# A change to a kernel

A Trainium2 kernel in Tile for eight cores. Each change is traced through the code before it is run; then its result is given, and at the end why.

## The inputs

From the reference program:

~~~python
kernel_name = 'mk_xattn_ffn_d1_seqx_r4_647808'
~~~

The reference program's inputs, by name, type and shape, before any split over the cores:

~~~text
x: bfloat16 [64, 128, 256]
ctx_1024: bfloat16 [64, 128, 256]
L0_xattn_igate_w: bfloat16 [8, 768]
L0_xattn_igate_b: bfloat16 [8]
L0_xattn_fgate_w: bfloat16 [8, 768]
L0_xattn_fgate_b: bfloat16 [8]
L0_xattn_ln_scale: bfloat16 [256]
L0_ffn_w1: bfloat16 [1024, 256]
L0_ffn_conv_w: bfloat16 [1024, 1, 3]
L0_ffn_conv_b: bfloat16 [1024]
L0_ffn_w2: bfloat16 [256, 1024]
~~~

## The kernel

This version passes the check below.

~~~python
import math
import ml_dtypes
import numpy as np
from concourse import bass, mybir
from concourse.libnrt import PhysicalAddress
from concourse.replica_groups import get_dma_mask_from_physical, logical_to_physical_core_id
AX = ("core_a", "core_b", "hbm")
BF = mybir.dt.bfloat16
F32 = mybir.dt.float32
F16 = mybir.dt.float16
I16 = mybir.dt.int16
ALU = mybir.AluOpType
ACT = mybir.ActivationFunctionType
AXL = mybir.AxisListType
ET = mybir.EngineType
NB = 8
GB = 4
FB = 2
NP = NB // FB
NH = 8
DH = 32
D = 256
HID = 1024
MAGIC = 1536.0
def input_shard_spec():
    return {"x": (AX, None, None), "ctx_1024": (AX, None, None)}
def _merge(*gens):
    todo = []
    for order, chunks in enumerate(gens):
        for i, c in enumerate(chunks):
            todo.append(((i + 0.5) / len(chunks), order, c))
    for _, _, c in sorted(todo, key=lambda t: (t[0], t[1])):
        c()
def kernel(tc, ins, outs):
    nc = tc.nc
    V, S, G, T = nc.vector, nc.scalar, nc.gpsimd, nc.tensor
    x, ctx, out = ins["x"], ins["ctx_1024"], outs[0]
    bf = ml_dtypes.bfloat16
    r = np.arange(128)
    head = np.array([4 * (n % 2) + 2 * (n // 4) + (n // 2) % 2 for n in range(NH)])
    maskh = (r[:, None] % 8 == head[None, :]).astype(np.float32)
    negm = np.where(r[:, None] <= r[None, :], 0.0, -1e30)
    cls = (r // 8) % 4
    c_b = nc.inline_tensor(np.concatenate([np.eye(128), maskh, negm], 1).astype(bf))
    abc = np.stack([cls == 3, cls < 2, (cls == 2) * 1.0 - (cls == 3) * 1.0, cls == 1, (cls > 1) * -1.0, (cls == 0) * 1.0 - (cls == 1) * 1.0], 1)
    c_f = nc.inline_tensor(np.concatenate([np.eye(128), abc], 1).astype(np.float32))
    c_h = nc.inline_tensor(np.eye(128, dtype=np.float16))
    cpool = tc.tile_pool(name="const", bufs=1)
    wpool = tc.tile_pool(name="work", bufs=2)
    ppool = tc.tile_pool(name="psum", bufs=2, space=bass.MemoryType.PSUM)
    dpool = tc.tile_pool(name="dram", bufs=1, space=bass.MemoryType.DRAM)
    with cpool as cp, wpool as wp, ppool as pp, dpool as dp:
        def aux(shape, dt, name):
            return pp.tile(shape, dt, name=name, tag="aux", bufs=2)
        cbt = cp.tile([128, 264], BF, name="cbt")
        cft = cp.tile([128, 134], F32, name="cft")
        idh = cp.tile([128, 128], F16, name="idh")
        idb, mskh, neg = cbt[:, 0:128], cbt[:, 128:136], cbt[:, 136:264]
        idf = cft[:, 0:128]
        alp, bet, gam, alp2, bet2, gam2 = (cft[:, 128 + i:129 + i] for i in range(6))
        xs = [cp.tile([128, FB, D], BF, name=f"xs{g}") for g in range(NP)]
        cx = [cp.tile([128, FB, D], BF, name=f"cx{g}") for g in range(NP)]
        xr = x[:, :, :].rearrange("b p d -> p b d")
        cr = ctx[:, :, :].rearrange("b p d -> p b d")
        wgr = cp.tile([64, 768], BF, name="wgr")
        gbr = cp.tile([128, 2], BF, name="gbr")
        w1s = cp.tile([128, 8, D], BF, name="w1s")
        w2s = cp.tile([128, 2, HID], BF, name="w2s")
        cbb = cp.tile([128, 8], BF, name="cbb")
        lnb = cp.tile([128, D], BF, name="lnb")
        cwd = dp.tile([3, HID], BF, name="cwd")
        cwb = cp.tile([128, 3, HID], BF, name="cwb")
        ld = nc.sync.dma_start
        def load_pair(g):
            ld(out=xs[g][:], in_=xr[:, g * FB:(g + 1) * FB])
            ld(out=cx[g][:], in_=cr[:, g * FB:(g + 1) * FB])
        load_pair(0)
        ld(out=cbt[:], in_=c_b[:, :])
        for i, nm in enumerate(("igate", "fgate")):
            src = ins[f"L0_xattn_{nm}_w"][:, :].unsqueeze(0).to_broadcast([4, 8, 768])
            ld(out=wgr[32 * i:32 * i + 32, :], in_=src)
        load_pair(1)
        for i, nm in enumerate(("igate", "fgate")):
            src = ins[f"L0_xattn_{nm}_b"][:].rearrange("(o n u) -> o n u", o=1, u=1).to_broadcast([16, 8, 1])
            ld(out=gbr[:, i:i + 1], in_=src)
        ld(out=cft[:], in_=c_f[:, :])
        ld(out=w1s[:], in_=ins["L0_ffn_w1"][:, :].rearrange("(m p) d -> p m d", p=128))
        ld(out=cwd[:], in_=ins["L0_ffn_conv_w"][:, :, :].rearrange("h o j -> (o j) h"))
        ld(out=idh[:], in_=c_h[:, :])
        load_pair(2)
        load_pair(3)
        ld(out=lnb[:], in_=ins["L0_xattn_ln_scale"][:].rearrange("(o n) -> o n", o=1).to_broadcast([128, D]))
        ld(out=cwb[:].rearrange("p j h -> p (j h)"), in_=cwd[:].rearrange("j h -> (j h)").rearrange("(o n) -> o n", o=1).to_broadcast([128, 3 * HID]))
        ld(out=cbb[:], in_=ins["L0_ffn_conv_b"][:].rearrange("(m p) -> p m", p=128))
        ld(out=w2s[:], in_=ins["L0_ffn_w2"][:, :].rearrange("(m p) d -> p m d", p=128))
        S.preload_act_table_set("natural_log_exp_and_others")
        ones = cp.tile([128, 128], BF, name="ones")
        G.memset(ones[:], 1.0)
        onesf = cp.tile([128, 128], F32, name="onesf")
        G.memset(onesf[:], 1.0)
        mhalf = cp.tile([128, 2], F32, name="mhalf")
        G.memset(mhalf[:], -0.5)
        lnc = cp.tile([128, 1], F32, name="lnc")
        G.memset(lnc[:], 0.5 * math.log(DH))
        mag = cp.tile([128, 1], F32, name="mag")
        G.memset(mag[:], -MAGIC)
        vaug = [cp.tile([128, FB, NH, DH + 1], BF, name=f"vaug{g}") for g in range(NP)]
        for t in vaug:
            G.memset(t[:, :, :, DH:DH + 1], 1.0)
        xqTs = [cp.tile([128, 2, FB, 130], BF, name=f"xqT{g}") for g in range(2)]
        for t in xqTs:
            G.memset(t[:, :, :, 0:1], 0.0)
            G.memset(t[:, :, :, 129:130], 0.0)
        cbf = cp.tile([128, 8], F32, name="cbf")
        wg = cp.tile([128, 6, 64], BF, name="wg")
        gbf = cp.tile([128, 2], F32, name="gbf")
        def gate_weights():
            pw = aux([128, 6, 64], BF, "pw")
            for k in range(6):
                T.transpose(pw[:, k], wgr[:, k * 128:(k + 1) * 128], idb[0:64, 0:64])
            S.copy(wg[:], pw[:])
            V.tensor_copy(gbf[:], gbr[:])
        qT = [cp.tile([128, FB, 2, 128], BF, name=f"qT{g}") for g in range(NP)]
        kT = [cp.tile([128, FB, 2, 128], BF, name=f"kT{g}") for g in range(NP)]
        lnq = {}
        def ln1(g):
            h = {}
            def ctxt():
                pt = pp.tile([128, FB, 2, 128], BF, name="pt", tag="mm")
                for f in range(FB):
                    for k in range(2):
                        T.transpose(pt[:, f, k], cx[g][:, f, k * 128:(k + 1) * 128], idb)
                S.copy(kT[g][:], pt[:])
            def stats():
                mv = wp.tile([128, FB, 2], F32, name="mv1")
                for f in range(FB):
                    st = wp.tile([128, 6], F32, name="st1")
                    V.bn_stats(st[:], xs[g][:, f])
                    V.bn_aggr(mv[:, f], st[:])
                rs = wp.tile([128, FB], F32, name="rs1")
                V.tensor_scalar(rs[:], mv[:, :, 1], 1e-5, None, op0=ALU.add)
                G.tensor_tensor(rs[:], rs[:], mhalf[:], op=ALU.pow)
                h["mv"], h["rs"] = mv, rs
            def apply():
                q = wp.tile([128, FB, D], BF, name="q")
                for f in range(FB):
                    V.tensor_scalar(q[:, f], xs[g][:, f], h["mv"][:, f, 0:1], h["rs"][:, f:f + 1], op0=ALU.subtract, op1=ALU.mult)
                pt = pp.tile([128, FB, 2, 128], BF, name="pt", tag="mm")
                for f in range(FB):
                    for k in range(2):
                        T.transpose(pt[:, f, k], q[:, f, k * 128:(k + 1) * 128], idb)
                S.copy(qT[g][:], pt[:])
            def va():
                G.tensor_copy(vaug[g][:, :, :, 0:DH], cx[g][:].rearrange("p f (h e) -> p f h e", h=NH))
            return [ctxt, stats, apply, va]
        Dm = [cp.tile([128, 2, 2, FB, 256], BF, name=f"Dm{g}") for g in range(NP)]
        en = [cp.tile([128, GB, NH], F32, name=f"en{g}") for g in range(2)]
        def gates(g):
            h = {}
            def c0():
                pz = aux([128, 2, 128], F32, "pz")
                for ty in (1, 0):
                    for k in range(6):
                        for bb in range(GB):
                            T.matmul(pz[32 * bb:32 * bb + 32, ty], lhsT=wg[:, k, 32 * ty:32 * ty + 32], rhs=(qT if k < 2 else kT)[g * 2 + bb // FB][:, bb % FB, k % 2], start=(k == 0), stop=(k == 5))
                ab = wp.tile([128, 128], F32, name="ab")
                S.activation(ab[:], pz[:, 1], ACT.Abs, bias=gbf[:, 1:2])
                S.activation(ab[:], ab[:], ACT.Exp, scale=-1.0)
                S.activation(ab[:], ab[:], ACT.Ln, bias=1.0)
                z0 = wp.tile([128, 128], F32, name="z0")
                V.tensor_scalar(z0[:], pz[:, 1], gbf[:, 1:2], 0.0, op0=ALU.add, op1=ALU.min)
                h.update(pz=pz, ab=ab, z0=z0)
            def c0b():
                pz, ab, z0 = h["pz"], h["ab"], h["z0"]
                cs = wp.tile([128, 128], F32, name="cs")
                V.tensor_tensor_scan(cs[:], z0[:], ab[:], 0.0, op0=ALU.add, op1=ALU.subtract)
                a = wp.tile([128, 128], F32, name="a")
                V.scalar_tensor_tensor(a[:], pz[:, 0], gbf[:, 0:1], cs[:], op0=ALU.add, op1=ALU.subtract)
                h.update(cs=cs, a=a)
            def c1():
                cs, a = h["cs"], h["a"]
                Mt = wp.tile([128, 128], F32, name="Mt")
                V.tensor_tensor_scan(Mt[:], a[:], a[:], -3.0e38, op0=ALU.max, op1=ALU.max)
                at = wp.tile([128, 128], F32, name="at")
                S.activation(at[:], a[:], ACT.Identity, scale=alp2, bias=bet2)
                mt = wp.tile([128, 128], F32, name="mt")
                S.activation(mt[:], Mt[:], ACT.Identity, scale=alp, bias=bet)
                Mh = wp.tile([128, 128], BF, name="Mh")
                V.tensor_copy(Mh[:], Mt[:])
                ah = wp.tile([128, 128], BF, name="ah")
                V.tensor_copy(ah[:], a[:])
                Rb = wp.tile([128, 1, 128], BF, name="Rb")
                V.scalar_tensor_tensor(Rb[:, 0], Mh[:], gam, mt[:], op0=ALU.mult, op1=ALU.add)
                Rms = []
                for hf in range(2):
                    Rm = wp.tile([128, NH // 2, 128], BF, name=f"Rm{hf}")
                    eng = V if hf == 0 else G
                    eng.tensor_tensor(Rm[:], Rb[:].to_broadcast([128, 4, 128]), mskh[:, 4 * hf:4 * hf + 4].unsqueeze(2).to_broadcast([128, 4, 128]), op=ALU.mult)
                    Rms.append(Rm)
                Lb = wp.tile([128, 128], BF, name="Lb")
                V.scalar_tensor_tensor(Lb[:], ah[:], gam2, at[:], op0=ALU.mult, op1=ALU.add)
                V.tensor_tensor(cs[:], cs[:], Mt[:], op=ALU.add)
                h.update(Rm=Rms, Lb=Lb)
            def c3():
                pm = aux([128, GB, NH], F32, "pm")
                T.matmul(pm[:], lhsT=h["cs"][:], rhs=idf.rearrange("p (b c h) -> p b c h", b=GB, c=4)[:, :, 0], start=True, stop=True)
                S.activation(en[g][:], pm[:], ACT.Exp, scale=-1.0, bias=lnc[:])
            def dm(u, hf):
                def run():
                    pd = pp.tile([128, 2, 512], F32, name="pd", tag="qk")
                    for f in range(FB):
                        T.matmul(pd[:, f], lhsT=idb, rhs=neg.unsqueeze(1).to_broadcast([128, 4, 128]), start=True, stop=False)
                    for f in range(FB):
                        p0 = 32 * (2 * u + f)
                        T.matmul(pd[:, f], lhsT=h["Lb"][p0:p0 + 32], rhs=h["Rm"][hf][p0:p0 + 32], start=False, stop=True)
                    S.activation(Dm[g * 2 + u][:, hf].rearrange("p i f s -> p f i s"), pd[:].rearrange("p f (i s) -> p f i s", i=2), ACT.Exp)
                return run
            return [c0, c0b, c1, dm(0, 0), dm(0, 1), c3, dm(1, 0), dm(1, 1)]
        mw, wts = {}, {}
        W1 = cp.tile([128, 2, 3, HID], BF, name="W1")
        W2 = cp.tile([128, 8, D], BF, name="W2")
        def wmean(nm, w):
            def run():
                junk = wp.tile([128, 2048], BF, name="junk", bufs=1)
                sa = cp.tile([128, 1], F32, name=f"sa{nm}")
                S.activation(junk[:], w[:].rearrange("p m d -> p (m d)"), ACT.Abs, accum_out=sa[:])
                mw[nm] = sa
            return run
        def wscale(nm):
            def run():
                sa = mw[nm]
                ps = aux([128, 1], F32, "ps")
                T.matmul(ps[:], lhsT=onesf[:], rhs=sa[:], start=True, stop=True)
                m_ = cp.tile([128, 1], F32, name=f"mw{nm}")
                V.tensor_scalar(m_[:], ps[:], 1.0 / (HID * D), 1e-5, op0=ALU.mult, op1=ALU.max)
                mr = cp.tile([128, 1], F32, name=f"mr{nm}")
                V.reciprocal(mr[:], m_[:])
                mw[nm] = (m_, mr)
            return run
        def wtern(nm, w):
            def run():
                wt = cp.tile([128, 2048], F16, name=f"wt{nm}")
                V.tensor_scalar(wt[:], w[:].rearrange("p m d -> p (m d)"), mw[nm][1][:], MAGIC, op0=ALU.mult, op1=ALU.add)
                V.tensor_scalar(wt[:], wt[:], MAGIC - 1.0, MAGIC + 1.0, op0=ALU.max, op1=ALU.min)
                wts[nm] = wt
            return run
        w1T = cp.tile([128, 2, HID], BF, name="w1T")
        def w1trans(k):
            def run():
                wt = wts["1"][:].rearrange("p (m d) -> p m d", m=8)
                pt = pp.tile([128, 8, 128], F16, name="ptw", tag="mm")
                for m in range(8):
                    T.transpose(pt[:, m], wt[:, m, k * 128:(k + 1) * 128], idh[:])
                V.tensor_scalar(w1T[:, k], pt[:].rearrange("p m h -> p (m h)"), -MAGIC, None, op0=ALU.add)
            return run
        def w1fold(k, j):
            def run():
                eng = V if j < 2 else G
                eng.tensor_tensor(W1[:, k, j], w1T[:, k], cwb[:, j], op=ALU.mult)
            return run
        def w2trans(half):
            def run():
                wt = wts["2"][:].rearrange("p (m d) -> p m d", m=2)
                pt = pp.tile([128, 4, 2, 128], F16, name="ptv", tag="mm")
                for kk in range(4):
                    k = half * 4 + kk
                    for m in range(2):
                        T.transpose(pt[:, kk, m], wt[:, m, k * 128:(k + 1) * 128], idh[:])
                S.activation(W2[:, half * 4:(half + 1) * 4], pt[:].rearrange("p k m d -> p k (m d)"), ACT.Identity, bias=mag[:])
            return run
        ys = [cp.tile([128, FB, D], BF, name=f"ys{g}") for g in range(NP)]
        x2s, mxs = {}, {}
        def attn(g):
            h = {}
            def qkm(hf):
                def run():
                    pq = pp.tile([128, 2, FB, 2, 128], F32, name="pq", tag="qk")
                    for f in range(FB):
                        for j in range(2):
                            for i2 in range(2):
                                p0 = 32 * (2 * hf + i2)
                                T.matmul(pq[:, i2, f, j], lhsT=kT[g][p0:p0 + 32, f, j], rhs=qT[g][p0:p0 + 32, f, j], start=True, stop=True)
                    h[hf] = pq
                return run
            def cm(hf):
                def run():
                    if hf == 0:
                        h["C"] = wp.tile([128, 2, 2, FB, 256], BF, name="C")
                    V.tensor_tensor(h["C"][:, hf].rearrange("p i f s -> p i (f s)"), h[hf][:].rearrange("p i f j s -> p i (f j s)"), Dm[g][:, hf].rearrange("p i f s -> p i (f s)"), op=ALU.mult)
                return run
            def num(f):
                def run():
                    if f == 0:
                        h["hS"] = wp.tile([128, FB, NH, DH], F32, name="hS")
                        h["sh"] = wp.tile([128, 2, FB], F32, name="sh")
                    b = g * FB + f
                    hS, sh = h["hS"], h["sh"]
                    pn = aux([128, NH, DH + 1], F32, "pn")
                    for n in range(NH):
                        i, j = n % 4, n // 4
                        T.matmul(pn[:, n], lhsT=h["C"][:, i // 2, i % 2, f, j * 128:(j + 1) * 128], rhs=vaug[g][:, f, n], start=True, stop=True)
                    den = wp.tile([128, NH, 1], F32, name="den")
                    V.scalar_tensor_tensor(den[:, :, 0], pn[:, :, DH], -1.0, en[b // GB][:, b % GB], op0=ALU.mult, op1=ALU.max)
                    V.tensor_tensor(den[:, :, 0], pn[:, :, DH], den[:, :, 0], op=ALU.max)
                    V.tensor_scalar(den[:, :, 0], den[:, :, 0], 1e-6 * math.sqrt(DH), None, op0=ALU.add)
                    V.reciprocal(den[:], den[:])
                    junk = wp.tile([128, D], BF, name="junk2")
                    V.tensor_tensor_reduce(hS[:, f], pn[:, :, 0:DH], den[:].to_broadcast([128, NH, DH]), 1.0, 0.0, ALU.mult, ALU.add, sh[:, 0, f:f + 1])
                    S.activation(junk[:], hS[:, f].rearrange("p h e -> p (h e)"), ACT.Square, accum_out=sh[:, 1, f:f + 1])
                return run
            def stat():
                h["r"], h["nmr"] = moments(h["sh"], True)
            def apply():
                t = wp.tile([128, FB, D], F32, name="t1")
                for f in range(FB):
                    S.activation(t[:, f], h["hS"][:, f].rearrange("p h e -> p (h e)"), ACT.Identity, scale=h["r"][:, f:f + 1], bias=h["nmr"][:, f:f + 1])
                    G.tensor_tensor(t[:, f], t[:, f], lnb[:], op=ALU.mult)
                h["t"] = t
            def resid():
                x2 = wp.tile([128, FB, D], F32, name="x2", bufs=4)
                mx = wp.tile([128, 4, FB], F32, name="mx")
                junk = wp.tile([128, D], BF, name="junk2")
                for f in range(FB):
                    V.tensor_tensor_reduce(x2[:, f], h["t"][:, f], xs[g][:, f], 1.0, -3.0e38, ALU.add, ALU.max, mx[:, 0, f:f + 1])
                    S.activation(junk[:], x2[:, f], ACT.Copy, accum_out=mx[:, 2, f:f + 1])
                    S.activation(junk[:], x2[:, f], ACT.Square, accum_out=mx[:, 3, f:f + 1])
                x2s[g], mxs[g] = x2, mx
            return [qkm(0), cm(0), qkm(1), cm(1), num(0), num(1), stat, apply, resid]
        def moments(s, full):
            nm = wp.tile([128, FB], F32, name="nm_")
            v = wp.tile([128, FB], F32, name="v_")
            q = wp.tile([128, FB], F32, name="q_")
            V.tensor_scalar(nm[:], s[:, 0], -1.0 / D, 0.0, op0=ALU.mult, op1=ALU.add)
            V.tensor_scalar(v[:], s[:, 1], 1.0 / D, 1e-5, op0=ALU.mult, op1=ALU.add)
            V.tensor_tensor(q[:], nm[:], nm[:], op=ALU.mult)
            V.tensor_tensor(v[:], v[:], q[:], op=ALU.subtract)
            rr = wp.tile([128, FB], F32, name="r_")
            G.tensor_tensor(rr[:], v[:], mhalf[:], op=ALU.pow)
            if full:
                V.tensor_tensor(nm[:], nm[:], rr[:], op=ALU.mult)
            return rr, nm
        def quant(g):
            h = {}
            def c0():
                V.tensor_reduce(mxs[g][:, 1], x2s[g][:], axis=AXL.X, op=ALU.min)
                h["r"], h["nm"] = moments(mxs[g][:, 2:4], False)
            def c1():
                mx, rr, nm = mxs[g], h["r"], h["nm"]
                d = wp.tile([128, 4, FB], F32, name="d_")
                V.tensor_tensor(d[:, 0], mx[:, 0], nm[:], op=ALU.add)
                V.scalar_tensor_tensor(d[:, 1], mx[:, 1], -1.0, nm[:], op0=ALU.mult, op1=ALU.subtract)
                V.tensor_tensor(d[:, 0], d[:, 0], d[:, 1], op=ALU.max)
                V.tensor_tensor(d[:, 0], d[:, 0], rr[:], op=ALU.mult)
                V.tensor_scalar(d[:, 0], d[:, 0], 1e-5, 1.0 / 127.0, op0=ALU.max, op1=ALU.mult)
                V.reciprocal(d[:, 1], d[:, 0])
                V.tensor_tensor(d[:, 1], d[:, 1], rr[:], op=ALU.mult)
                V.tensor_tensor(d[:, 2], nm[:], d[:, 1], op=ALU.mult)
                V.tensor_scalar(d[:, 2], d[:, 2], MAGIC, None, op0=ALU.add)
                V.tensor_scalar(d[:, 3], d[:, 0], mw["1"][0][:], None, op0=ALU.mult)
                h["d"] = d
            def c2():
                d = h["d"]
                ch = wp.tile([128, FB, D], F16, name="ch")
                xq = wp.tile([128, FB, D], BF, name="xq")
                for f in range(FB):
                    V.tensor_scalar(ch[:, f], x2s[g][:, f], d[:, 1, f:f + 1], d[:, 2, f:f + 1], op0=ALU.mult, op1=ALU.add)
                    G.tensor_scalar(xq[:, f], ch[:, f], -MAGIC, d[:, 3, f:f + 1], op0=ALU.add, op1=ALU.mult)
                h["xq"] = xq
            def c3():
                pt = aux([128, 2, FB, 128], BF, "ptq")
                for f in range(FB):
                    for k in range(2):
                        T.transpose(pt[:, k, f], h["xq"][:, f, k * 128:(k + 1) * 128], idb)
                S.copy(xqTs[g % 2][:, :, :, 1:129], pt[:])
            return [c0, c1, c2, c3]
        hss = {}
        def ffn1(g):
            def tile(m):
                def run():
                    if m == 0:
                        hss[g] = wp.tile([128, 8, FB * 128], BF, name="hs")
                    ph = pp.tile([128, FB * 128], F32, name="ph", tag="mm")
                    i = 0
                    for j in range(3):
                        for k in range(2):
                            T.matmul(ph[:], lhsT=W1[:, k, j, m * 128:(m + 1) * 128], rhs=xqTs[g % 2][:, k, :, j:j + 128], start=(i == 0), stop=(i == 5))
                            i += 1
                    S.activation(hss[g][:, m], ph[:], ACT.Silu, bias=cbf[:, m:m + 1])
                return run
            return [tile(m) for m in range(8)]
        def ffn2(g):
            h = {}
            def c0():
                hs = hss[g]
                ha = wp.tile([128, 8, FB * 128], I16, name="ha", bufs=1)
                V.tensor_scalar(ha[:], hs[:].bitcast(I16), 0x7FFF, None, op0=ALU.bitwise_and)
                h["hb"] = ha[:].bitcast(BF)
            def c1():
                hb = h["hb"]
                f1 = wp.tile([128, 4, FB * 128], BF, name="f1", bufs=1)
                V.tensor_tensor(f1[:], hb[:, 0:4], hb[:, 4:8], op=ALU.max)
                V.tensor_tensor(f1[:, 0:2], f1[:, 0:2], f1[:, 2:4], op=ALU.max)
                f3 = wp.tile([128, FB, 128], BF, name="f3")
                V.tensor_tensor(f3[:].rearrange("p f t -> p (f t)"), f1[:, 0], f1[:, 1], op=ALU.max)
                pf = aux([128, FB, 128], BF, "pf")
                for f in range(FB):
                    T.transpose(pf[:, f], f3[:, f], idb)
                h["pf"] = pf
            def c2():
                am = wp.tile([128, FB], F32, name="am2")
                V.tensor_reduce(am[:], h["pf"][:], axis=AXL.X, op=ALU.max)
                V.tensor_scalar(am[:], am[:], 1e-5, 1.0 / 127.0, op0=ALU.max, op1=ALU.mult)
                sb = wp.tile([128, FB, 1], BF, name="sb")
                with nc.allow_low_precision(reason="bf16 quantisation scale, the same one dequantises"):
                    V.reciprocal(sb[:, :, 0], am[:])
                dg = wp.tile([128, FB, 128], BF, name="dg")
                G.tensor_tensor(dg[:], idb.unsqueeze(1).to_broadcast([128, FB, 128]), sb[:].to_broadcast([128, FB, 128]), op=ALU.mult)
                iv = wp.tile([128, FB], F32, name="iv")
                V.reciprocal(iv[:], sb[:, :, 0])
                V.tensor_scalar(iv[:], iv[:], mw["2"][0][:], None, op0=ALU.mult)
                pb = aux([128, FB * 128], F32, "pb")
                T.matmul(pb[:], lhsT=ones[:], rhs=dg[:].rearrange("p f t -> p (f t)"), start=True, stop=True)
                sbc = wp.tile([128, 1, FB * 128], BF, name="sbc")
                S.copy(sbc[:, 0], pb[:])
                h.update(iv=iv, sbc=sbc)
            def c3():
                hi = wp.tile([128, 8, FB * 128], I16, name="hi", bufs=1)
                hq = wp.tile([128, 8, FB * 128], BF, name="hq")
                for u in range(2):
                    sl = slice(4 * u, 4 * u + 4)
                    V.tensor_tensor(hi[:, sl], hss[g][:, sl], h["sbc"][:].to_broadcast([128, 4, FB * 128]), op=ALU.mult)
                    if u == 0:
                        G.tensor_copy(hq[:, sl], hi[:, sl])
                    else:
                        S.copy(hq[:, sl], hi[:, sl])
                h["hq"] = hq
            def mm2(f):
                def run():
                    py = aux([128, D], F32, "py")
                    for k in range(8):
                        kk = (k + 4) % 8
                        T.matmul(py[:], lhsT=h["hq"][:, kk, f * 128:(f + 1) * 128], rhs=W2[:, kk], start=(k == 0), stop=(k == 7))
                    yt = wp.tile([128, D], F32, name="yt")
                    S.activation(yt[:], py[:], ACT.Copy, scale=h["iv"][:, f:f + 1])
                    G.tensor_tensor(ys[g][:, f], yt[:], x2s[g][:, f], op=ALU.add)
                    if f == FB - 1:
                        nc.sync.dma_start(out=out[g * FB:(g + 1) * FB].rearrange("b p d -> p b d"), in_=ys[g][:])
                return run
            return [c0, c1, c2, c3, mm2(0), mm2(1)]
        every = [cp.tile([128, 8, FB, D], BF, name=f"every{g}") for g in range(NP)]
        with tc.collective(replica_groups=[list(range(8))], shared_outs=[e[:] for e in every], sems=NP) as cc:
            def gather(g):
                def run():
                    for arm in tc.SwitchCoreId([ET.Pool, ET.SP], n=128):
                        rank = arm.logical % 8
                        root = logical_to_physical_core_id(arm.logical - rank, arm.node_id_4)
                        if rank == 0:
                            if g == 0:
                                cc.wait_entry_barrier(synchronizes=[e[:] for e in every])
                            n = sum(bin(get_dma_mask_from_physical(logical_to_physical_core_id(arm.logical + s, arm.node_id_4), root)).count("1") for s in range(1, 8))
                            cc.wait_inc(cc.sems[g], n, acquire=[every[g][:]])
                            for s in range(1, 8):
                                b0 = s * NB + g * FB
                                nc.sync.dma_start(out=out[b0:b0 + FB].rearrange("b p d -> p b d"), in_=every[g][:, s])
                        else:
                            pa = PhysicalAddress.from_phys(root, node_id=arm.node_id_4)
                            mask = get_dma_mask_from_physical(arm.pa.phys, root)
                            cc.remote_dma(every[g][:, rank], ys[g][:], remote_sem=cc.sems[g], pid=pa.pnc, routing_id=pa.rid, dma_engine_mask=mask)
                return run
            L, G0, A0, Q0 = [ln1(g) for g in range(NP)], gates(0), attn(0), quant(0)
            G1 = gates(1)
            with tc.manual_schedule():
                gate_weights()
                for c in (L[0][0], L[0][1], L[1][0], L[1][1], L[0][2], L[1][2], L[0][3], L[1][3]):
                    c()
                G0[0]()
                wmean("1", w1s)()
                G0[1]()
                G0[2]()
                wscale("1")()
                G0[3]()
                wtern("1", w1s)()
                G0[4]()
                G0[5]()
                A0[0]()
                A0[2]()
                w1trans(0)()
                A0[1]()
                A0[3]()
                A0[4]()
                w1trans(1)()
                A0[5]()
                G0[6]()
                L[2][0]()
                A0[6]()
                w1fold(0, 0)()
                w1fold(1, 0)()
                A0[7]()
                L[2][1]()
                G0[7]()
                A0[8]()
                L[3][0]()
                w1fold(0, 1)()
                Q0[0]()
                w1fold(1, 1)()
                L[2][2]()
                Q0[1]()
                L[3][1]()
                Q0[2]()
                L[3][2]()
                Q0[3]()
                w1fold(0, 2)()
                w1fold(1, 2)()
                L[2][3]()
                L[3][3]()
                V.tensor_copy(cbf[:], cbb[:])
                for c in G1:
                    c()
                wmean("2", w2s)()
                wscale("2")()
                wtern("2", w2s)()
            _merge([w2trans(0), w2trans(1)], attn(1))
            _merge(ffn1(0), quant(1), attn(2))
            _merge(ffn1(1), ffn2(0) + [gather(0)], quant(2), attn(3))
            _merge(ffn1(2), ffn2(1) + [gather(1)], quant(3))
            _merge(ffn1(3), ffn2(2) + [gather(2)])
            _merge(ffn2(3) + [gather(3)])
~~~

## The check

Each version is built for the chip and then run in the instruction-level simulator with its race detector on. The run must end, and the outputs must be finite and agree with the reference within bounds. A version can fail by a data race, a semaphore race, a deadlock, NaN or inf, wrong values, a read of memory that it has not written, or a refusal by the build. The simulator fills memory that was never written with NaN and refuses most reads of bytes that still belong to an earlier tile. Tile gives a tile its slot at its first write; tiles of one tag take their slots in the order in which the code first writes them, while other ready work may be reordered; a deadlock over slots is found when the kernel is built. The race detector takes semaphore waits and drains, with what follows from them, as order. Queue order serves between TensorE's matmuls and transposes, except in the row-tile case below; on another engine it does not order a compute instruction's write after an earlier compute instruction's read, whatever the distance. It also counts as data races, when nothing orders them, two engines on one PSUM bank and 32-partition quadrant, reads included; two matmuls from different row tiles of one tiling mode into one bank and quadrant; and two Pool instructions in which different Q7 cores both read or both write the same 16 partitions, the cores being counted from each operand's start partition. A wait on an engine's compute instruction covers its earlier compute instructions. Most reads of SBUF or PSUM bytes last written under another tensor's name are refused, padding included.

## Change 1, to the kernel above

~~~diff
--- before.py
+++ after.py
@@ -41,10 +41,11 @@
     maskh = (r[:, None] % 8 == head[None, :]).astype(np.float32)
     negm = np.where(r[:, None] <= r[None, :], 0.0, -1e30)
     cls = (r // 8) % 4
-    c_b = nc.inline_tensor(np.concatenate([np.eye(128), maskh, negm], 1).astype(bf))
-    abc = np.stack([cls == 3, cls < 2, (cls == 2) * 1.0 - (cls == 3) * 1.0, cls == 1, (cls > 1) * -1.0, (cls == 0) * 1.0 - (cls == 1) * 1.0], 1)
-    c_f = nc.inline_tensor(np.concatenate([np.eye(128), abc], 1).astype(np.float32))
-    c_h = nc.inline_tensor(np.eye(128, dtype=np.float16))
+    sel = np.stack([cls == 3, cls < 2, (cls == 2) * 1.0 - (cls == 3) * 1.0, cls == 1, (cls > 1) * -1.0, (cls == 0) * 1.0 - (cls == 1) * 1.0], 1)
+    c_all = nc.inline_tensor(np.concatenate([
+        np.concatenate([np.eye(128), maskh, negm], 1).astype(bf),
+        np.concatenate([np.eye(128), sel], 1).astype(np.float32).view(bf),
+        np.eye(128).astype(np.float16).view(bf)], 1))
     cpool = tc.tile_pool(name="const", bufs=1)
     wpool = tc.tile_pool(name="work", bufs=2)
     ppool = tc.tile_pool(name="psum", bufs=2, space=bass.MemoryType.PSUM)
@@ -52,14 +53,16 @@
     with cpool as cp, wpool as wp, ppool as pp, dpool as dp:
         def aux(shape, dt, name):
             return pp.tile(shape, dt, name=name, tag="aux", bufs=2)
-        cbt = cp.tile([128, 264], BF, name="cbt")
-        cft = cp.tile([128, 134], F32, name="cft")
-        idh = cp.tile([128, 128], F16, name="idh")
-        idb, mskh, neg = cbt[:, 0:128], cbt[:, 128:136], cbt[:, 136:264]
+        cst = cp.tile([128, 660], BF, name="cst")
+        idb, mskh, neg = cst[:, 0:128], cst[:, 128:136], cst[:, 136:264]
+        cft = cst[:, 264:532].bitcast(F32)
+        idh = cst[:, 532:660].bitcast(F16)
         idf = cft[:, 0:128]
         alp, bet, gam, alp2, bet2, gam2 = (cft[:, 128 + i:129 + i] for i in range(6))
-        xs = [cp.tile([128, FB, D], BF, name=f"xs{g}") for g in range(NP)]
-        cx = [cp.tile([128, FB, D], BF, name=f"cx{g}") for g in range(NP)]
+        xa = [cp.tile([128, n, D], BF, name=f"xa{i}") for i, n in enumerate((FB, FB, 2 * FB))]
+        ca = [cp.tile([128, n, D], BF, name=f"ca{i}") for i, n in enumerate((FB, FB, 2 * FB))]
+        xs = [xa[0][:], xa[1][:], xa[2][:, 0:FB], xa[2][:, FB:2 * FB]]
+        cx = [ca[0][:], ca[1][:], ca[2][:, 0:FB], ca[2][:, FB:2 * FB]]
         xr = x[:, :, :].rearrange("b p d -> p b d")
         cr = ctx[:, :, :].rearrange("b p d -> p b d")
         wgr = cp.tile([64, 768], BF, name="wgr")
@@ -71,24 +74,21 @@
         cwd = dp.tile([3, HID], BF, name="cwd")
         cwb = cp.tile([128, 3, HID], BF, name="cwb")
         ld = nc.sync.dma_start
-        def load_pair(g):
-            ld(out=xs[g][:], in_=xr[:, g * FB:(g + 1) * FB])
-            ld(out=cx[g][:], in_=cr[:, g * FB:(g + 1) * FB])
-        load_pair(0)
-        ld(out=cbt[:], in_=c_b[:, :])
+        def load(i, lo, hi):
+            ld(out=xa[i][:], in_=xr[:, lo:hi])
+            ld(out=ca[i][:], in_=cr[:, lo:hi])
+        load(0, 0, FB)
+        ld(out=cst[:], in_=c_all[:, :])
         for i, nm in enumerate(("igate", "fgate")):
             src = ins[f"L0_xattn_{nm}_w"][:, :].unsqueeze(0).to_broadcast([4, 8, 768])
             ld(out=wgr[32 * i:32 * i + 32, :], in_=src)
-        load_pair(1)
+        load(1, FB, 2 * FB)
         for i, nm in enumerate(("igate", "fgate")):
             src = ins[f"L0_xattn_{nm}_b"][:].rearrange("(o n u) -> o n u", o=1, u=1).to_broadcast([16, 8, 1])
             ld(out=gbr[:, i:i + 1], in_=src)
-        ld(out=cft[:], in_=c_f[:, :])
         ld(out=w1s[:], in_=ins["L0_ffn_w1"][:, :].rearrange("(m p) d -> p m d", p=128))
         ld(out=cwd[:], in_=ins["L0_ffn_conv_w"][:, :, :].rearrange("h o j -> (o j) h"))
-        ld(out=idh[:], in_=c_h[:, :])
-        load_pair(2)
-        load_pair(3)
+        load(2, 2 * FB, 4 * FB)
         ld(out=lnb[:], in_=ins["L0_xattn_ln_scale"][:].rearrange("(o n) -> o n", o=1).to_broadcast([128, D]))
         ld(out=cwb[:].rearrange("p j h -> p (j h)"), in_=cwd[:].rearrange("j h -> (j h)").rearrange("(o n) -> o n", o=1).to_broadcast([128, 3 * HID]))
         ld(out=cbb[:], in_=ins["L0_ffn_conv_b"][:].rearrange("(m p) -> p m", p=128))
@@ -119,7 +119,6 @@
             for k in range(6):
                 T.transpose(pw[:, k], wgr[:, k * 128:(k + 1) * 128], idb[0:64, 0:64])
             S.copy(wg[:], pw[:])
-            V.tensor_copy(gbf[:], gbr[:])
         qT = [cp.tile([128, FB, 2, 128], BF, name=f"qT{g}") for g in range(NP)]
         kT = [cp.tile([128, FB, 2, 128], BF, name=f"kT{g}") for g in range(NP)]
         lnq = {}
@@ -151,13 +150,15 @@
                         T.transpose(pt[:, f, k], q[:, f, k * 128:(k + 1) * 128], idb)
                 S.copy(qT[g][:], pt[:])
             def va():
-                G.tensor_copy(vaug[g][:, :, :, 0:DH], cx[g][:].rearrange("p f (h e) -> p f h e", h=NH))
+                G.tensor_copy(vaug[g][:, :, :, 0:DH], cx[g].rearrange("p f (h e) -> p f h e", h=NH))
             return [ctxt, stats, apply, va]
         Dm = [cp.tile([128, 2, 2, FB, 256], BF, name=f"Dm{g}") for g in range(NP)]
         en = [cp.tile([128, GB, NH], F32, name=f"en{g}") for g in range(2)]
         def gates(g):
             h = {}
             def c0():
+                if g == 0:
+                    V.tensor_copy(gbf[:], gbr[:])
                 pz = aux([128, 2, 128], F32, "pz")
                 for ty in (1, 0):
                     for k in range(6):
@@ -250,12 +251,12 @@
                 wt = wts["1"][:].rearrange("p (m d) -> p m d", m=8)
                 pt = pp.tile([128, 8, 128], F16, name="ptw", tag="mm")
                 for m in range(8):
-                    T.transpose(pt[:, m], wt[:, m, k * 128:(k + 1) * 128], idh[:])
-                V.tensor_scalar(w1T[:, k], pt[:].rearrange("p m h -> p (m h)"), -MAGIC, None, op0=ALU.add)
+                    T.transpose(pt[:, m], wt[:, m, k * 128:(k + 1) * 128], idh)
+                S.activation(w1T[:, k], pt[:].rearrange("p m h -> p (m h)"), ACT.Identity, bias=mag[:])
             return run
         def w1fold(k, j):
             def run():
-                eng = V if j < 2 else G
+                eng = V if j == 2 and k == 1 else G
                 eng.tensor_tensor(W1[:, k, j], w1T[:, k], cwb[:, j], op=ALU.mult)
             return run
         def w2trans(half):
@@ -265,12 +266,12 @@
                 for kk in range(4):
                     k = half * 4 + kk
                     for m in range(2):
-                        T.transpose(pt[:, kk, m], wt[:, m, k * 128:(k + 1) * 128], idh[:])
+                        T.transpose(pt[:, kk, m], wt[:, m, k * 128:(k + 1) * 128], idh)
                 S.activation(W2[:, half * 4:(half + 1) * 4], pt[:].rearrange("p k m d -> p k (m d)"), ACT.Identity, bias=mag[:])
             return run
         ys = [cp.tile([128, FB, D], BF, name=f"ys{g}") for g in range(NP)]
         x2s, mxs = {}, {}
-        def attn(g):
+        def attn(g, fast=False):
             h = {}
             def qkm(hf):
                 def run():
@@ -304,6 +305,9 @@
                     V.tensor_tensor(den[:, :, 0], pn[:, :, DH], den[:, :, 0], op=ALU.max)
                     V.tensor_scalar(den[:, :, 0], den[:, :, 0], 1e-6 * math.sqrt(DH), None, op0=ALU.add)
                     V.reciprocal(den[:], den[:])
+                    if fast:
+                        V.tensor_tensor(hS[:, f], pn[:, :, 0:DH], den[:].to_broadcast([128, NH, DH]), op=ALU.mult)
+                        return
                     junk = wp.tile([128, D], BF, name="junk2")
                     V.tensor_tensor_reduce(hS[:, f], pn[:, :, 0:DH], den[:].to_broadcast([128, NH, DH]), 1.0, 0.0, ALU.mult, ALU.add, sh[:, 0, f:f + 1])
                     S.activation(junk[:], hS[:, f].rearrange("p h e -> p (h e)"), ACT.Square, accum_out=sh[:, 1, f:f + 1])
@@ -325,7 +329,30 @@
                     S.activation(junk[:], x2[:, f], ACT.Copy, accum_out=mx[:, 2, f:f + 1])
                     S.activation(junk[:], x2[:, f], ACT.Square, accum_out=mx[:, 3, f:f + 1])
                 x2s[g], mxs[g] = x2, mx
-            return [qkm(0), cm(0), qkm(1), cm(1), num(0), num(1), stat, apply, resid]
+            def fstat():
+                h["mv"], h["r"] = bn_moments([h["hS"][:, f].rearrange("p h e -> p (h e)") for f in range(FB)])
+            def fapply():
+                t = wp.tile([128, FB, D], F32, name="t1")
+                for f in range(FB):
+                    V.scalar_tensor_tensor(t[:, f], h["hS"][:, f].rearrange("p h e -> p (h e)"), h["mv"][:, f, 0:1], lnb[:], op0=ALU.subtract, op1=ALU.mult)
+                h["t"] = t
+            def fresid():
+                x2 = wp.tile([128, FB, D], F32, name="x2", bufs=4)
+                for f in range(FB):
+                    V.scalar_tensor_tensor(x2[:, f], h["t"][:, f], h["r"][:, f:f + 1], xs[g][:, f], op0=ALU.mult, op1=ALU.add)
+                x2s[g] = x2
+            head = [qkm(0), cm(0), qkm(1), cm(1), num(0), num(1)]
+            return head + ([fstat, fapply, fresid] if fast else [stat, apply, resid])
+        def bn_moments(rows):
+            mv = wp.tile([128, FB, 2], F32, name="mv2")
+            rr = wp.tile([128, FB], F32, name="rr2")
+            for f in range(FB):
+                st = wp.tile([128, 6], F32, name="st2")
+                V.bn_stats(st[:], rows[f])
+                V.bn_aggr(mv[:, f], st[:])
+            V.tensor_scalar(rr[:], mv[:, :, 1], 1e-5, None, op0=ALU.add)
+            G.tensor_tensor(rr[:], rr[:], mhalf[:], op=ALU.pow)
+            return mv, rr
         def moments(s, full):
             nm = wp.tile([128, FB], F32, name="nm_")
             v = wp.tile([128, FB], F32, name="v_")
@@ -339,9 +366,17 @@
             if full:
                 V.tensor_tensor(nm[:], nm[:], rr[:], op=ALU.mult)
             return rr, nm
-        def quant(g):
+        def quant(g, fast=False):
             h = {}
             def c0():
+                if fast:
+                    mxs[g] = wp.tile([128, 4, FB], F32, name="mx")
+                    mv, h["r"] = bn_moments([x2s[g][:, f] for f in range(FB)])
+                    h["nm"] = wp.tile([128, FB], F32, name="nm_")
+                    V.tensor_scalar(h["nm"][:], mv[:, :, 0], -1.0, None, op0=ALU.mult)
+                    V.tensor_reduce(mxs[g][:, 0], x2s[g][:], axis=AXL.X, op=ALU.max)
+                    V.tensor_reduce(mxs[g][:, 1], x2s[g][:], axis=AXL.X, op=ALU.min)
+                    return
                 V.tensor_reduce(mxs[g][:, 1], x2s[g][:], axis=AXL.X, op=ALU.min)
                 h["r"], h["nm"] = moments(mxs[g][:, 2:4], False)
             def c1():
@@ -364,7 +399,7 @@
                 xq = wp.tile([128, FB, D], BF, name="xq")
                 for f in range(FB):
                     V.tensor_scalar(ch[:, f], x2s[g][:, f], d[:, 1, f:f + 1], d[:, 2, f:f + 1], op0=ALU.mult, op1=ALU.add)
-                    G.tensor_scalar(xq[:, f], ch[:, f], -MAGIC, d[:, 3, f:f + 1], op0=ALU.add, op1=ALU.mult)
+                    (V if fast else G).tensor_scalar(xq[:, f], ch[:, f], -MAGIC, d[:, 3, f:f + 1], op0=ALU.add, op1=ALU.mult)
                 h["xq"] = xq
             def c3():
                 pt = aux([128, 2, FB, 128], BF, "ptq")
@@ -467,58 +502,18 @@
                             mask = get_dma_mask_from_physical(arm.pa.phys, root)
                             cc.remote_dma(every[g][:, rank], ys[g][:], remote_sem=cc.sems[g], pid=pa.pnc, routing_id=pa.rid, dma_engine_mask=mask)
                 return run
-            L, G0, A0, Q0 = [ln1(g) for g in range(NP)], gates(0), attn(0), quant(0)
-            G1 = gates(1)
+            L, G0, G1 = [ln1(g) for g in range(NP)], gates(0), gates(1)
+            A0, Q0 = attn(0, True), quant(0, True)
+            w1f = [w1fold(k, j) for j in range(3) for k in range(2)]
             with tc.manual_schedule():
-                gate_weights()
-                for c in (L[0][0], L[0][1], L[1][0], L[1][1], L[0][2], L[1][2], L[0][3], L[1][3]):
+                for c in (L[0][0], gate_weights, L[0][1], L[1][0], L[1][1], L[0][2], L[1][2], wmean("1", w1s),
+                          G0[0], L[0][3], L[2][1], G0[1], G0[2], L[1][3], wscale("1"), G0[3],
+                          L[2][0], L[3][1], L[2][2], wtern("1", w1s), G0[4], A0[0], A0[1], L[3][0], A0[2], A0[3], L[3][2],
+                          w1trans(0), w1trans(1), *w1f[:4], G0[5], A0[4], A0[5], A0[6], A0[7], G1[0],
+                          A0[8], G1[1], Q0[0], G0[6], G0[7], Q0[1], G1[2], Q0[2], w1f[4], w1f[5], Q0[3],
+                          L[2][3], L[3][3], G1[3], G1[4], G1[5], G1[6], G1[7], wmean("2", w2s), wscale("2"), wtern("2", w2s)):
                     c()
-                G0[0]()
-                wmean("1", w1s)()
-                G0[1]()
-                G0[2]()
-                wscale("1")()
-                G0[3]()
-                wtern("1", w1s)()
-                G0[4]()
-                G0[5]()
-                A0[0]()
-                A0[2]()
-                w1trans(0)()
-                A0[1]()
-                A0[3]()
-                A0[4]()
-                w1trans(1)()
-                A0[5]()
-                G0[6]()
-                L[2][0]()
-                A0[6]()
-                w1fold(0, 0)()
-                w1fold(1, 0)()
-                A0[7]()
-                L[2][1]()
-                G0[7]()
-                A0[8]()
-                L[3][0]()
-                w1fold(0, 1)()
-                Q0[0]()
-                w1fold(1, 1)()
-                L[2][2]()
-                Q0[1]()
-                L[3][1]()
-                Q0[2]()
-                L[3][2]()
-                Q0[3]()
-                w1fold(0, 2)()
-                w1fold(1, 2)()
-                L[2][3]()
-                L[3][3]()
                 V.tensor_copy(cbf[:], cbb[:])
-                for c in G1:
-                    c()
-                wmean("2", w2s)()
-                wscale("2")()
-                wtern("2", w2s)()
             _merge([w2trans(0), w2trans(1)], attn(1))
             _merge(ffn1(0), quant(1), attn(2))
             _merge(ffn1(1), ffn2(0) + [gather(0)], quant(2), attn(3))
~~~

### Trace

1. Hunks in order.
 - Constants: three inline tensors become one bf16 `c_all`, loaded into `cst` [128, 660]; `idb`, `mskh`, `neg`, `cft` and `idh` become views, two of them bitcast.
 - Inputs: `xa`/`ca` of sizes 2, 2, 4; `xs`/`cx` become views; fewer loads.
 - The `gbf` copy moves from `gate_weights` into `gates(0).c0`.
 - `w1trans` evacuates on ScalarE; `w1fold` goes to Pool except (1, 2).
 - `attn`, `quant`: a `fast` form for group 0, with `bn_moments` and new tags `mv2`, `rr2`, `st2`.
 - The manual schedule is reordered, with `gates(1)` interleaved.

2. Constant layout. The bf16 part has 128 + 8 + 128 = 264 columns. The fp32 part has 134 columns, hence 268 bf16. The fp16 part has 128. The sum is 660, as declared. `cst[:, 264:532]` starts at byte 528 = 4·132 and has 268 columns, giving 134 fp32; the row of 1320 bytes is 330 fp32. `cst[:, 532:660]` gives 128 fp16. Both starts are multiples of the element size, which is the start rule the Trainium skill states on its SBUF page. `.view(bf)` needs a contiguous last axis: concatenation with the C-ordered `np.eye` gives that. A same-dtype concatenation and a bf16-to-bf16 DMA keep the bits. The halves of 1.0 and -1.0 are 0x0000, 0x3f80 and 0xbf80, and fp16 one is 0x3c00; none is NaN as bf16. Order of the six columns: `sel` has the same list as `abc`. No fault here.

3. Does a view read bytes under another name? All come from `cst`, written by one DMA `ld(out=cst[:], in_=c_all[:, :])`. A bitcast AP is already used with `hs[:].bitcast(I16)`. `idh` without `[:]` is an AP already. The name stays `cst`.

4. Input views. `xs[2]` is `xa[2][:, 0:2]`, loaded from batches 4:8, so batches 4 and 5; `xs[3]` is 6 and 7. Users write `xs[g][:, f]` and `cx[g][:, f, ...]`, legal on an AP; `va` drops its `[:]`. Indices agree.

5. Who writes `gbf` before its first read? `V.tensor_copy(gbf[:], gbr[:])` stands at the head of G0[0], before the Abs that takes `bias=gbf[:, 1:2]`. G1[0] comes later and reads the same bytes. Closed by that line.

6. `w1trans`: `pt` is 8·128 fp16 = 2 KiB, one bank. ScalarE reads PSUM and writes SBUF, with bias -1536; the values 1535, 1536, 1537 give -1, 0, 1 exactly. `mag` was memset before. `w1fold` on Pool has only SBUF operands, all starting at partition 0, so core k touches only its own partitions. `w1f` runs j outer, k inner: entries 0 to 3 are (0,0), (1,0), (0,1), (1,1); 4 and 5 are (0,2) and (1,2). All six are issued before `ffn1(0)`.

7. Does the new order use anything not yet produced? By hand:
 - G0[0] needs `qT[0]`, `qT[1]`, `kT[0]`, `kT[1]`, `wg`: L[0][2], L[1][2], L[0][0], L[1][0] and `gate_weights` precede.
 - `wscale("1")` follows `wmean`; `wtern` follows `wscale`.
 - A0[1] needs `Dm[0][:, 0]` from G0[3]; A0[3] needs G0[4].
 - A0[4] reads `vaug[0]` (L[0][3]) and `en[0]` (G0[5]).
 - G1[0] reads groups 2 and 3: L[2][0], L[3][0], L[2][2] and L[3][2] all stand before.
 - Q0[1] reads `mw["1"][0]`, a tuple since `wscale`.
 - `attn(1)` needs `Dm[1]` from G0[6], G0[7], and `vaug[1]`.
 Every Python name and buffer exists when used.

8. Slots of `aux`, two. Sequence: pw, pz(G0), ps, pm, pn0, pn1, pz(G1), ptq, pm(G1), ps("2"). ps needs pw, copied long before. pm needs pz(G0), last read in G0[1], before. pn0 needs ps, read in `wscale`. pn1 needs pm, read in G0[5]. pz(G1) needs pn0, read in A0[4]. ptq needs pn1, read in A0[5]. pm(G1) needs pz(G1), last read in G1[1], before. No release stands after the request.

9. Slots of `qk`: pd, pd, pq0, pq1, pd, pd, then G1's. pq0 needs the first pd, read by the Exp in G0[3]; pq1 needs the second, G0[4]; G0[6] needs pq0, read in A0[1]; G0[7] needs pq1, read in A0[3]. `mm` is written and evacuated inside single chunks. A successor in another row tile starts only after the evacuation, which itself follows the earlier matmuls, so the row-tile bank rule is kept.

10. Slots of `work`. `mv1`/`rs1` number 3 (L[2][1]) follows L[0][2]; number 4 (L[3][1]) follows L[1][2]. Gate tiles: two calls, two slots. `Lb` and `Rm` of G0 live until G0[7], and G1[2] takes the other slot. `junk` has one slot: "1" is done before "2". `rr2` and `mv2`: A0 takes the first, Q0[0] the second. Is A0's `rr2` still held at Q0[0]? Its last read is A0[8], earlier anyway. `nm_` number 1 is Q0's, number 2 is `attn(1)`; in the next merge quant(1) c0 takes number 3, Q0's reads being over. `mx` likewise. `x2` has four for four groups.

11. `h["sh"]` in the fast form is created and never written, since `num` returns before it. Does it hold a slot or get read? A slot is given at the first write, so none is held; `fstat` reads `hS` only. What the builder does with an unaccessed tile is not printed.

12. Fast arithmetic. `hS = pn * den` takes one PSUM input, legal for VectorE, with `den` [128, 8, 1] broadcast to 32. `fapply` gives (hS - mean)·lnb; `fresid` multiplies by r and adds x: the same layer norm, with r per partition moved past lnb. `bn_stats` on 256 columns fills `st2`, as in `stats`; eps 1e-5 and power -0.5 match.

13. Fast `quant`: `nm` = -mean; `mx[:, 0]` is the max, `mx[:, 1]` the min, both written before c1 reads them. c1 reads rows 0 and 1 only; rows 2 and 3 stay unread, so no NaN. `xq` on VectorE has an immediate then a pointer scalar, fp16 in, bf16 out, SBUF only: legal.

14. Same-engine neighbours: VectorE now runs `bn_aggr`, the add, then `fapply` reading `mv` as a pointer scalar. The Trainium skill's VectorE page warns that a fresh [P,1] scalar is read stale without a semaphore. These are Tile tiles outside any critical section, and Tile generates the semaphores from tracked accesses, so the wait is emitted. All SBUF inputs start at partition 0, so no quadrant mismatch.

15. Weighing. No ordered dependency is broken and no slot is asked for before its holder's last access. The growth of space is three tiny tags. The riskiest new access is the fp32 and fp16 reading of `cst`, closed by `cft = cst[:, 264:532].bitcast(F32)` agreeing with the 264/268/128 layout. The remaining doubt is the builder's view of the unwritten `sh` and of a sliced bitcast. The forecast is a pass.

Verdict before the run: it passes the check (chance of passing: 86 in 100).

### Result

The version passed the check.

## Why change 1 passed

A near version read memory that it had not written, or went out of bounds:

~~~text
concourse.bass_interp.WorkerFailure: Worker process crashed during simulation: 1 (exit code 1), 2 (exit code 1), 3 (exit code 1), 4 (exit code 1), 5 (exit code 1), 6 (exit code 1), 7 (exit code 1), 8 (exit code 1)
Worker 1 raised RuntimeError: Attempt to read data for sbuf tensor en0_178 (id: 46) accessed memory that's uninitialized
(The other workers' errors are in this exception's `raised`, and on stderr.)
~~~

From that version to this one:

~~~diff
--- before.py
+++ after.py
@@ -510,5 +510,5 @@
                           G0[0], L[0][3], L[2][1], G0[1], G0[2], L[1][3], wscale("1"), G0[3],
                           L[2][0], L[3][1], L[2][2], wtern("1", w1s), G0[4], A0[0], A0[1], L[3][0], A0[2], A0[3], L[3][2],
-                          w1trans(0), w1trans(1), *w1f[:4], A0[4], A0[5], G0[5], A0[6], A0[7], G1[0],
+                          w1trans(0), w1trans(1), *w1f[:4], G0[5], A0[4], A0[5], A0[6], A0[7], G1[0],
                           A0[8], G1[1], Q0[0], G0[6], G0[7], Q0[1], G1[2], Q0[2], w1f[4], w1f[5], Q0[3],
                           L[2][3], L[3][3], G1[3], G1[4], G1[5], G1[6], G1[7], wmean("2", w2s), wscale("2"), wtern("2", w2s)):
~~~

The place most likely to break is the reordered list, because Tile derives its dependencies from the accesses as the code issues them. `num` reads `en[b // GB][:, b % GB]`. For group 0 that is `en[0]`, and its only writer is G0[5], that is `c3`: `S.activation(en[g][:], pm[:], ACT.Exp, scale=-1.0, bias=lnc[:])`. The passing order `*w1f[:4], G0[5], A0[4], A0[5]` issues that write before both `num` chunks, so each read has a producer to wait for.

The near version had `A0[4], A0[5], G0[5]`. Both `num` chunks then read `en[0]` with no write issued before them, so no dependency could hold them back. The run stopped with "Attempt to read data for sbuf tensor en0_178 ... uninitialized", which names that tile; the reader is likely the `scalar_tensor_tensor` that forms `den`. The only difference between the two versions is the place of `G0[5]`.

The deciding rule comes from the code's issue order and the message: a tile's producer must be issued before its consumer. `en[1]` is safe likewise: G1[5] is in the manual list, before `attn(2)`, the first group with `b // GB` equal to 1.

On a chip. No chip run of this version is shown, and a pass in the simulator leaves that open.

The trace in hindsight. The forecast was right. Step 7 decided it: "A0[4] reads `vaug[0]` (L[0][3]) and `en[0]` (G0[5])" is exactly the pair that the near version broke, and G0[5] stands ahead of A0[4]. Step 8's "Sequence: pw, pz(G0), ps, pm, pn0, pn1, pz(G1), ptq, pm(G1), ps("2")" is true: recounted against the list, the ten entries agree. Step 2's 264 + 268 + 128 = 660 also agrees. The pass settles the open doubts of steps 11 and 15: the builder accepts the `sh` tile that is never accessed in the fast form, and the bitcasts of sliced `cst`.

To carry over. When a schedule list is reordered by hand, find for each moved chunk every tile it writes and check that each reader chunk still comes later in the list, since a read issued before its only write has nothing to wait for.
